# A change to a kernel

A Trainium2 kernel in raw Bass. Each change is traced through the code before it is run; then its result is given, and at the end why.

## The inputs

From the reference program:

~~~python
kernel_name = 'mk_adaln_ffn_d2_seqx_r8_230b3b'
~~~

The reference program's inputs, by name, type and shape:

~~~text
x: float32 [8, 256, 128]
itok_B_0_2: int32 [8]
itok_B_0_8: int32 [8]
L0_cond_W1: float32 [128, 32]
L0_cond_b1: float32 [32]
L0_cond_v: float32 [32]
L0_ffn_gate_weight: float32 [8, 128]
L0_ffn_w1: float32 [8, 512, 128]
L0_ffn_b1: float32 [8, 512]
L0_ffn_w2: float32 [8, 128, 512]
L0_ffn_b2: float32 [8, 128]
L1_cond_W1: float32 [10, 128, 32]
L1_cond_b1: float32 [10, 32]
L1_cond_W2: float32 [10, 32, 128]
L1_cond_b2: float32 [10, 128]
L1_cond_gamma: float32 [10, 128]
L1_cond_beta: float32 [10, 128]
L1_ffn_gate_w: float32 [128, 8]
L1_ffn_w1: float32 [8, 128, 512]
L1_ffn_b1: float32 [8, 512]
L1_ffn_w2: float32 [8, 512, 128]
L1_ffn_b2: float32 [8, 128]
L1_ffn_gamma: float32 [128]
L1_ffn_beta: float32 [128]
~~~

## The kernel

This version passes the check below. Parts that the changes do not touch are left out, as marked.

~~~python
import numpy as np
import concourse.bass as bass
from concourse import mybir
from contextlib import ExitStack
F32 = mybir.dt.float32
F32R = mybir.dt.float32r
BF16 = mybir.dt.bfloat16
F16 = mybir.dt.float16
I32 = mybir.dt.int32
U32 = mybir.dt.uint32
ACT = mybir.ActivationFunctionType
ALU = mybir.AluOpType
# ... lines 13 to 28 left out
WS, XS, HS = 64.0, 16.0, 8.0
XP = 256.0
NR = 8
FULL = [(0, 2), (0, 2)]
AT = {
# ... lines 34 to 78 left out
    "raw": 2.6,
# ... lines 80 to 113 left out
def build_adaln_ffn(nc, t, out):
# ... lines 115 to 131 left out
    with ExitStack() as ctx:
        def sb(name, shape, dt=F32):
            return ctx.enter_context(nc.sbuf_tensor(name, shape, dt))
        def sem(name):
            return ctx.enter_context(nc.semaphore(name))
# ... lines 137 to 197 left out
        xbl = sb("xbl", [128, 512], F16)
        ident16 = sb("ident16", [128, 128], F16)
        h16 = sb("h16", [128, NH, 512], F16)
        l16 = sb("l16", [128, NH, 512], F16)
        scx = nc.dram_tensor("sorted_in", [E * CAP + TS, 2 * D], F16, kind="Internal").ap()
        scy = nc.dram_tensor("sorted_out", [NTL * TS, D], F32, kind="Internal").ap()
        xs = sb("xs", [128, TA, 2 * D], F16)
        n2f = sb("n2f", [128, 4 * D])
        off16 = sb("off16", [128, E], BF16)
        OH = sb("OH", [128, 2, TA, E])
        OB = sb("OB", [128, TA, E], BF16)
        wA = sb("wA", [128, TA, 2])
        triu = sb("triu", [128, 128], BF16)
        oh2 = sb("oh2", [128, 2, 4, E])
        region = sb("region", [128, E])
        zer = sb("zer", [128, ZC * D])
        e8 = sb("e8", [128, 4, E])
        ci = sb("ci", [128, E], I32)
        idx = sb("idx", [128, 2, TA], U32)
        pk2 = sb("pk2", [128, 2, TA])
        idx2 = sb("idx2", [128, 2, TA], U32)
        it256 = sb("it256", [128, NTL])
        cmp_ = sb("cmp_", [128, NTL, E])
        cmp2 = sb("cmp2", [128, NTL, E])
        tef = sb("tef", [128, 2, NTL])
        tei = sb("tei", [128, 3, NTL], I32)
        wraw = sb("wraw", [128, 2, 1024])
        wr = wraw[:, :, :].rearrange("p a n -> p (a n)")
        xr = wr.bitcast(F16)[:, 0:NX * 512].rearrange("p (k z d) -> p k z d", k=NX, z=2)
        xt = sb("xt", [128, NX, 2 * TS], F16)
        yo = sb("yo", [128, NY, 2 * D])
        mo1 = sb("mo1", [128, 2, D])
        mo = sb("mo", [128, 2, D])
        whl = sb("whl", [128, 2 * E * 512], F16)
        wh = whl[:, 0:E * 512].rearrange("p (e n) -> p e n", e=E)
        wl = whl[:, E * 512:2 * E * 512].rearrange("p (e n) -> p e n", e=E)
        w2 = sb("w2", [128, E, 512])
        w2s = w2[:, :, :].rearrange("p e n -> p (e n)").bitcast(F16).rearrange("p (e n) -> p e n", e=E)
        yg = whl[:, :].bitcast(F32)[:, 0:2 * TA * D].rearrange("p (k d) -> p k d", d=D)
        h32 = sb("h32", [128, NH, 512])
        tmp = sb("tmp", [128, NTMP, 512])
        cw1 = sb("cw1", [D, B, A])
        cb1 = sb("cb1", [A, B])
        cw2 = sb("cw2", [128, B, D])
        fgc = sb("fgc", [D, 2])
        hTs = sb("hTs", [128, 512])
        st = sb("st", [128, 4, 6])
        mv = sb("mv", [128, 2, 4, 2])
        rs = sb("rs", [128, 2, 4])
        mhalf = sb("mhalf", [128, 4])
        n1 = sb("n1", [128, 4 * D])
        x2 = sb("x2", [128, 4 * D])
        xn32 = sb("xn32", [128, 512])
        lg = sb("lg", [128, 4, E])
        dd = sb("dd", [128, 4])
        ee = sb("ee", [128, 4])
        base = sb("base", [128, 4])
        wk = sb("wk", [128, 4, 2])
        wo = sb("wo", [128, 2, 4, E])
        c4 = sb("c4", [128, 4, 5])
        mx8 = sb("mx8", [128, 4, 8])
        ix8 = sb("ix8", [128, 4, 8], U32)
        iota8 = sb("iota8", [128, 4, E])
        oh = sb("oh", [128, 2, 4, E])
        cw = sb("cw", [128, 4, E])
        cwT = sb("cwT", [32, 128])
        bank = [ctx.enter_context(nc.psum_tensor(f"bank{i}", [128, 512], F32)) for i in range(8)]
        ld = {}
        def load_sem(name):
            ld[name] = sem("ld_" + name)
            return ld[name]
        s_m1 = sem("s_m1")
        s_g = sem("s_g")
        s_hia = sem("s_hia")
        s_hid = sem("s_hid")
        s_lo = sem("s_lo")
        s_m2 = sem("s_m2")
        s_ysv = sem("s_ysv")
        s_tmp = sem("s_tmp")
        s_tma = sem("s_tma")
        s_acc = sem("s_acc")
        s_w = sem("s_w")
        s_ws = sem("s_ws")
        s_wh = sem("s_wh")
        s_wv = sem("s_wv")
        s_w16h = sem("s_w16h")
        s_w16 = sem("s_w16")
        s_w2b = [sem(f"s_w2b{e}") for e in range(E)]
        s_w2f = sem("s_w2f")
        t_rk = sem("t_rk")
        t_ix = sem("t_ix")
        t_pl = sem("t_pl")
        t_te = sem("t_te")
        t_z = sem("t_z")
        t_zm = sem("t_zm")
        t_sc = sem("t_sc")
        t_xr = [sem(f"t_xr{i}") for i in range(NX)]
        t_tr = sem("t_tr")
        t_xl = sem("t_xl")
        t_yo = sem("t_yo")
        t_ys = [sem(f"t_ys{i}") for i in range(NY)]
        t_yg = [sem(f"t_yg{i}") for i in range(TA)]
        t_mo1 = sem("t_mo1")
        t_mo = sem("t_mo")
        t_moe = sem("t_moe")
        t_b2 = sem("t_b2")
        s_ab = sem("s_ab")
        s_raw = [sem(f"s_raw{i}") for i in range(2)]
        s_G = [sem(f"s_G{i}") for i in range(NGS)]
        s_scr = sem("s_scr0")
        s_scr1 = [sem(f"s_scr1_{g}") for g in range(NG)]
        s_gtb = [sem(f"s_gtb{i}") for i in range(GA)]
        s_out = sem("s_out")
        p_at = sem("p_at")
        p_th = sem("p_th")
        p_sc = sem("p_sc")
        p_v = sem("p_v")
        p_m = sem("p_m")
        p_col = sem("p_col")
        p_pm = sem("p_pm")
        p_ex = sem("p_ex")
        p_po = sem("p_po")
        p_no = sem("p_no")
        p_tr = sem("p_tr")
        p_ev = sem("p_ev")
        p_lg = sem("p_lg")
        p_x = sem("p_x")
        p_row = sem("p_row")
        p_off = sem("p_off")
        p_lc = sem("p_lc")
        p_one = sem("p_one")
        b_cnt = sem("b_cnt")
        b_sum = sem("b_sum")
        b_upd = sem("b_upd")
        b_g = sem("b_g")
        b_gt = sem("b_gt")
        b_ev = sem("b_ev")
        m_h = sem("m_h")
        m_hs = sem("m_hs")
        m_xa = sem("m_xa")
        m_mv = sem("m_mv")
        m_rs = sem("m_rs")
        m_n1 = sem("m_n1")
        m_xh = sem("m_xh")
        m_xs = sem("m_xs")
        m_oh = sem("m_oh")
        m_x2 = sem("m_x2")
        m_mv2 = sem("m_mv2")
        m_rs2 = sem("m_rs2")
        m_n2 = sem("m_n2")
        m_x2T = sem("m_x2T")
        m_nT = sem("m_nT")
        m_u1 = sem("m_u1")
        m_nb = sem("m_nb")
        m_xn = sem("m_xn")
        m_sp = sem("m_sp")
        m_lg = sem("m_lg")
        m_d = sem("m_d")
        m_e = sem("m_e")
        m_dd = sem("m_dd")
        m_cw = sem("m_cw")
        m_cT = sem("m_cT")
        m_cE = sem("m_cE")
        m_one = sem("m_one")
        chain = {"dve": [sem("c_dve"), 0], "pool": [sem("c_pool"), 0], "act": [sem("c_act"), 0]}
        def link(eng, who, ins):
# ... lines 364 to 368 left out
        def at(q, pos, fn):
            Q[q].append((pos, len(Q[q]), fn))
# ... lines 371 to 405 left out
        def after(name, g):
            return PLACE[g].get(name, AT.get(name))
        terms = []
        kept = sorted(range(ND), key=lambda s: (STEPS[s][2], s))
        for s in range(NS0 + E):
            if s >= ND:
                terms.append((unit0(s) + 4 + LAG + AT["term"], "y", s))
            else:
                terms.append((4 * ND + AT["kept0"] + KEPT * kept.index(s), "y", s))
# ... lines 415 to 437 left out
        EX = [-40.0, -39.0, -38.0, -37.0, -36.0, -35.0, -34.0, -33.0]
# ... lines 439 to 472 left out
        for pos, key, free in misc:
            i = 0 if held[0][0] <= held[1][0] else 1
            mb[key] = (6 + i, held[i][1])
            held[i] = (pos + HOLD.get(key[0], 0.8), free)
# ... lines 477 to 548 left out
        def pe_m2(u):
# ... lines 550 to 552 left out
            def fn(pe):
# ... lines 554 to 580 left out
                if not SPLIT[u]:
                    j = FULL[layer].index(c)
# ... lines 583 to 585 left out
                if layer == 0:
                    j = 2 * NF + SPL0.index(c)
# ... lines 588 to 597 left out
        def act_gelu(u):
            kind, v, c = UNITS[u]
            def fn(act):
# ... lines 601 to 605 left out
                if kind == "tile":
                    for k in range(2):
                        last = act.activation(bank[u % 4][:, k * TS:k * TS + TS], bank[u % 4][:, k * TS:k * TS + TS],
                                              ACT.Gelu, bias=b1f[1][:, 2 * c + k:2 * c + k + 4 * (E - 1) + 1][:, bass.ds(r, 1)],
                                              scale=1.0 / (WS * XS))
# ... lines 611 to 614 left out
                act.activation(o, bank[u % 4][:, :],
                               ACT.Gelu if layer else ACT.Gelu_apprx_tanh,
                               bias=b1f[layer][:, e * 4 + c:e * 4 + c + 1],
                               scale=1.0 / (WS * XS) if layer else 1.0 / (WS * XP)).then_inc(s_g, 1)
            return fn
        def hi_part(q, u):
            def fn(eng):
# ... lines 622 to 626 left out
                else:
                    eng.tensor_scalar(dst, bank[u % 4][:, :], HS, None, ALU.mult).then_inc(s_hid, 1)
            return fn
        def lo_part(u):
            def fn(dve):
# ... lines 632 to 636 left out
                dve.scalar_tensor_tensor(l16[:, slot(u), :], bank[u % 4][:, :], HS, h16[:, slot(u), :],
                                         ALU.mult, ALU.subtract).then_inc(s_lo, 1)
# ... lines 639 to 657 left out
        def gated(i, v):
            def fn(dve):
# ... lines 660 to 672 left out
                dve.scalar_tensor_tensor(o, src, b2T[layer][:, e:e + 1], Gs[:, j % NGS, :], ALU.add, ALU.mult)\
# ... lines 674 to 689 left out
                    eng.wait_ge(m_xa, v + 1)
                a = acc[:, g * 512:g * 512 + 512]
                eng.tensor_tensor(a, a, tmp[:, i % NTMP, :], ALU.add).then_inc(s_acc, 1)
            return fn
        def add_moe(i, g):
            def fn(dve):
                dve.wait_ge(t_moe, 4 * g + 4)
                dve.wait_ge(s_ab, g + 1)
                dve.wait_ge(s_acc, i)
                a = acc[:, g * 512:g * 512 + 512]
                dve.tensor_tensor(a, a, bank[mb[("moe", g)][0]][:, :], ALU.add).then_inc(s_acc, 1)
            return fn
        def add_b2(g):
            def fn(dve):
                dve.wait_ge(t_b2, g + 1)
                dve.wait_ge(s_acc, max(done0[g], where[("x2", g)] + 1))
                a = acc[:, g * 512:g * 512 + 512]
                dve.tensor_tensor(a, a, bank[mb[("b2", g)][0]][:, :], ALU.add).then_inc(s_ab, 1)
            return fn
        for g in range(GA):
            at("dve", BP[g] + 0.02, add_b2(g))
        for i, (pos, kind, v) in enumerate(terms):
            if kind == "y":
                at("dve", pos, gated(i, v))
            elif kind == "x2":
                at("act", pos + AT["copied"], copied(i, kind, v))
            else:
                at("dve", pos + 0.05, add_moe(i, v))
                continue
            if i + 1 in done0.values() or (kind == "y" and v >= NS0):
                at("dve", pos + 0.05, add(i, kind, v))
            else:
                at("pool", pos + AT["add"], add(i, kind, v))
        def load_gates(j):
            ti = ys[j]
            s = terms[ti][2]
            layer, e, g, _ = STEPS[s]
            def fn(sp):
                if layer == 0:
                    sp.wait_ge(s_scr, 16)
                else:
                    sp.wait_ge(s_scr1[g], 16)
                if j >= NGS:
                    sp.wait_ge(*in_tmp(ys[j - NGS]))
                src = scr[layer][4 * g:4 * g + 4, e:e + 1, :].rearrange("t e p -> e t p")
                sp.dma_start(Gs[:, j % NGS, :].rearrange("q (t p) -> q t p", t=4),
                             src.to_broadcast([128, 4, 128])).then_inc(s_G[j % NGS], 16)
            return fn
        for j, ti in enumerate(ys):
            s = terms[ti][2]
            pos = terms[ys[j - NGS]][0] + 1.5 if j >= NGS else PG + 2
            if STEPS[s][0] == 1:
                jj = [i for i in ys if STEPS[terms[i][2]][0] == 1].index(ti)
                pos = max(pos, US + 36.2 + 2 * jj if jj < 3 else US + 42.2 + 0.1 * jj)
            at("sp", pos, load_gates(j))
        ORDER16 = [5, 6, 7, 0, 1, 2, 3, 4]
        NL = E
        def w_free(k):
            return -50.0 + 2 * k if k < 4 else -20.0 + 6.0 * (k - 4)
        P16 = 4 * ND + 6 + KEPT * ND + 2.0
        def w_pos(k):
            if k < NL:
                return w_free(k)
            return P16 + W16 * (k - NL)
        def loaded(k):
            return 16 * (k // 2 + 1)
        def raw_read(eng, k):
            if k < NL:
                eng.wait_ge(s_w, k + 1)
                eng.wait_ge(s_wv, k + 1)
            else:
                eng.wait_ge(s_w16, k - NL + 1)
        def load_w(k):
            def fn(sp):
                if k >= 2:
                    raw_read(sp, k - 2)
                src = t["w_0"][:, k, :] if k < NL else t["w_1"][:, ORDER16[k - NL], :]
                sp.dma_start(wraw[:, k % 2, :], src).then_inc(s_raw[k % 2], 16)
            return fn
        def scale_w(k):
# ... lines 770 to 780 stand in the diff
        def high_w(k):
            raw = wraw[:, k % 2, :]
            w2r, w2h, _ = w2_parts(k)
            def by_act(act):
                act.wait_ge(s_ws, k + 1)
                act.activation(wh[:, k, :], raw[:, 0:512], ACT.Copy)
                act.activation(w2h, w2r, ACT.Copy).then_inc(s_wh, 1)
            def by_pool(pool):
                pool.wait_ge(s_ws, k + 1)
                pool.tensor_copy(wh[:, k, :], raw[:, 0:512])
                pool.tensor_copy(w2h, w2r).then_inc(s_wh, 1)
            return by_act if k == 0 else by_pool
        def low_w(k):
            raw = wraw[:, k % 2, :]
            w2r, w2h, w2l = w2_parts(k)
            def fn(pool):
                pool.wait_ge(s_wh, k + 1)
                pool.tensor_tensor(wl[:, k, :], raw[:, 0:512], wh[:, k, :], ALU.subtract).then_inc(s_w, 1)
                if NF:
                    pool.tensor_scalar(w2[:, k, 0:NF * 128], raw[:, 512:512 + NF * 128], HS, None, ALU.mult)
                pool.tensor_tensor(w2l, w2r, w2h, ALU.subtract).then_inc(s_wv, 1)
            return fn
        last_kept = max(where[("y", s)] for s in range(ND))
        def w16_high(k):
            e = ORDER16[k - NL]
            def fn(act):
                act.wait_ge(s_raw[k % 2], loaded(k))
                act.wait_ge(*in_tmp(last_kept))
                act.activation(w16[:, e * 2048:e * 2048 + 1024], wraw[:, k % 2, :], ACT.Copy, scale=WS).then_inc(s_w16h, 1)
            return fn
        def w16_low(k):
            e = ORDER16[k - NL]
            def fn(dve):
                dve.wait_ge(s_w16h, k - NL + 1)
                dve.scalar_tensor_tensor(w16[:, e * 2048 + 1024:e * 2048 + 2048], wraw[:, k % 2, :], WS,
                                         w16[:, e * 2048:e * 2048 + 1024], ALU.mult, ALU.subtract).then_inc(s_w16, 1)
# ... lines 817 to 823 stand in the diff
                at("act", w_pos(k) + AT["w16h"], w16_high(k))
                at("dve", w_pos(k) + AT["w16l"], w16_low(k))
            if k:
                at("sp", -60.0 + k if k < 2 else w_pos(k - 2) + AT["raw"], load_w(k))
        def load_w2b(e):
            def fn(sp):
                if e == 0:
                    sp.wait_ge(s_m2, US)
                raw = t["w_1"][:, e, 512:1024].rearrange("p (c n) -> p c n", c=4)[:, FULL[1][0]:4:2, :]
                sp.dma_start(w2[:, e, 0:256].rearrange("p (c n) -> p c n", c=2), raw).then_inc(s_w2b[e], 16)
            return fn
        def scale_w2b(e):
            def fn(pool):
                pool.wait_ge(s_w2b[e], 16)
                pool.tensor_scalar(w2[:, e, 0:256], w2[:, e, 0:256], WS * HS, None, ALU.mult).then_inc(s_w2f, 1)
            return fn
        for e in range(E):
            at("sp", US + 8.2 + 2.0 * e, load_w2b(e))
            at("pool", US + 14.2 + 2.0 * e, scale_w2b(e))
        for name in ("c0", "c1", "ids", "xtm", "bitc", "ident", "ty", "sel", "identb", "g0"):
            load_sem(name)
        for g in range(NG):
            load_sem(f"x{g}")
        load_sem("mask")
        def load_x(eng, g):
            eng.dma_start(acc[:, g * 512:g * 512 + 512], t["xT"][:, g * 512:g * 512 + 512]).then_inc(ld[f"x{g}"], 16)
        def sp_loads(sp):
            sp.dma_start(w1c[:, :], t["w1c"]).then_inc(ld["c0"], 16)
            load_x(sp, 0)
            load_x(sp, 1)
            sp.wait_ge(ld["x0"], 16)
            sp.dma_start(maskt[:, :, :], t["maskt"].rearrange("k p c -> p k c")).then_inc(ld["mask"], 16)
            load_w(0)(sp)
            sp.dma_start(xtm[:, :, 0:D], t["xtm"]).then_inc(ld["xtm"], 16)
        def pool_loads(pool):
            pool.wait_ge(t_zm, 1)
            pool.dma_start(selr[0:B, :], t["sel"]).then_inc(ld["sel"], 16)
        def sp_loads2(sp):
            sp.dma_start(bitc[:, :], t["bitc"]).then_inc(ld["bitc"], 16)
        def act_loads(act):
            act.dma_start(ids[:, :], t["ids"].rearrange("(a n) -> a n", a=1)).then_inc(ld["ids"], 16)
            act.dma_start(cst[:, :], t["cst"]).then_inc(ld["c1"], 16)
            act.dma_start(ty[:, :], t["ids"][0:B].rearrange("(n a) -> n a", a=1)).then_inc(ld["ty"], 16)
            load_x(act, 2)
            load_x(act, 3)
            act.dma_start(ident[:, :], t["ident"]).then_inc(ld["ident"], 16)
            act.dma_start(identb[:, :], t["identb"]).then_inc(ld["identb"], 16)
            act.dma_start(gw0[:, :], t["gw0"]).then_inc(ld["g0"], 16)
            act.dma_start(b1f[0][:, :], t["b1_0"]).then_inc(ld["g0"], 16)
        at("sp", -100, sp_loads)
        at("sp", -57.5, sp_loads2)
        at("act", -101, act_loads)
        for name in ("bias", "gw1", "fgc", "iota8", "sort", "lang"):
            load_sem(name)
        def sp_consts(sp):
            for i in range(2):
                sp.dma_start(b2T[i][:, :], t[f"b2T_{i}"]).then_inc(ld["bias"], 16)
            sp.dma_start(b2f[:, :], t["b2_1"]).then_inc(ld["bias"], 16)
            sp.dma_start(b1f[1][:, :], t["b1_1"]).then_inc(ld["bias"], 16)
            sp.dma_start(gw1[:, :], t["gw1"]).then_inc(ld["gw1"], 16)
            sp.dma_start(fgc[:, :], t["fgc"]).then_inc(ld["fgc"], 16)
            sp.dma_start(iota8[:, :, :], t["iota8"]).then_inc(ld["iota8"], 16)
            sp.dma_start(triu[:, :], t["triu"]).then_inc(ld["sort"], 16)
            sp.dma_start(it256[:, :], t["it256"]).then_inc(ld["sort"], 16)
            sp.dma_start(region[:, :], t["region"]).then_inc(ld["sort"], 16)
            sp.dma_start(off16[:, :], t["off16"]).then_inc(ld["sort"], 16)
        zr = scx.rearrange("(n p c) d -> n p (c d)", p=128, c=ZC)
        def sp_zero(i):
            def fn(sp):
                if i == 0:
                    sp.wait_ge(t_zm, 3)
                sp.dma_start(zr[i, :, :], zer[:, :].bitcast(F16)).then_inc(t_z, 16)
            return fn
        def sp_lang(b):
            def fn(sp):
                if b == 0:
                    sp.wait_ge(m_one, 3)
                r = sp.value_load(lid[0:1, b:b + 1], min_val=0, max_val=LANGS - 1)
                sp.dma_start(cw1[:, b, :], t["cw1"][bass.ds(r, 1), :, :].rearrange("a p c -> p (a c)")).then_inc(ld["lang"], 16)
                sp.dma_start(cb1[:, b:b + 1], t["cb1"][bass.ds(r, 1), :].rearrange("a p -> p a")).then_inc(ld["lang"], 16)
# ... lines 904 to 911 left out
        def behind(k):
            return w_pos(k - 2) + AT["raw"] + 0.1
# ... lines 914 to 1013 left out
        def norm(b):
            def fn(dve):
# ... lines 1016 to 1021 left out
                ln(dve.tensor_tensor(rr[:, b % 2, 0, :], pb[:, D:512:256],
                                     maskt[:, mask_kind(dve, "dve", b), 512:514].rearrange("p a n -> p (a n)"), ALU.mult))
                ln(dve.reciprocal(rr[:, b % 2, 1, :], rr[:, b % 2, 0, :]))
                for j in range(2):
                    last = dve.tensor_scalar(ptm[:, b % 2, j * 128:j * 128 + 128], pb[:, j * 256:j * 256 + D],
                                             rr[:, b % 2, 1, j:j + 1], None, ALU.mult)
                last.then_inc(p_no, 1)
            return fn
        def xsplit(b):
            def fn(dve):
# ... lines 1032 to 1034 left out
                link(dve, "dve", dve.tensor_scalar(o_h, pT[:, b % 2, :], XP, None, ALU.mult))
                dve.scalar_tensor_tensor(o_l, pT[:, b % 2, :], XP, o_h, ALU.mult, ALU.subtract).then_inc(p_x, 1)
# ... lines 1037 to 1043 left out
        for b in range(B):
# ... lines 1045 to 1048 left out
            at("act", p + PD[2] if b > 1 else EX[4 + b] + 0.5, evac(b))
# ... lines 1050 to 1073 left out
        for b in range(B):
            at("pe", EX[b], exponent(b))
            at("act", EX[b] + 0.45, act_exponent(b))
        at("act", -100, act_prologue)
        def dve_prologue(dve):
# ... lines 1079 to 1083 left out
            dve.tensor_scalar(vz[:, :], vm[:, :], vc[:, 0:1], None, ALU.mult).then_inc(p_v, 1)
# ... lines 1085 to 1087 left out
            for k in range(3):
                last = dve.tensor_scalar(off_t[:, k:k + 1], ty[:, :], float(k), -BIG, ALU.is_equal, ALU.mult)
# ... lines 1090 to 1132 left out
        def bis_update(r):
            def fn(dve):
# ... lines 1135 to 1138 left out
                if r == 0:
                    ln(dve.tensor_scalar(bis[:, 0:1], o[:, 0:1], float(T_POS), None, ALU.is_lt))
                    ln(dve.tensor_scalar(bis[:, 1:2], bis[:, 0:1], -2.0, 1.0, ALU.mult, ALU.add))
                    ln(dve.tensor_scalar(bis[:, 2:3], bis[:, 0:1], float(KTH - T_POS), float(T_POS), ALU.mult, ALU.add))
                    ln(dve.tensor_scalar(L2[:, :], L32[:, :], bis[:, 1:2], None, ALU.mult))
# ... lines 1144 to 1150 left out
                ln(dve.tensor_scalar(inc_i[:, :], bis[:, 3:4], float(2 ** shift), None, ALU.mult))
# ... lines 1152 to 1157 left out
                else:
                    ln(dve.tensor_scalar(bis[:, 4:5], cur_i[:, 0:1].bitcast(F32), bis[:, 1:2], None, ALU.mult))
                    dve.scalar_tensor_tensor(G0[:, :], L32[:, :], bis[:, 4:5], L32[:, :], ALU.is_ge, ALU.mult)\
# ... lines 1161 to 1170 left out
        def gates0_ev(act):
            act.wait_ge(b_gt, 1)
            act.activation(gT0[:, :], bank[mb[("gT0", 0)][0]][:, 0:128], ACT.Copy,
                           scale=1.0 / (WS * HS)).then_inc(b_ev, 1)
# ... lines 1175 to 1180 left out
        def mid(g):
# ... lines 1182 to 1236 left out
            def dve_s1(dve):
# ... lines 1238 to 1243 left out
                for i in range(4):
                    last = dve.scalar_tensor_tensor(n1[:, i * 128:i * 128 + 128], o[:, i * 128:i * 128 + 128], mv[:, 0, i, 0:1],
                                                    gbc[:, 2 * g + i // 2, 0:D], ALU.subtract, ALU.mult)
# ... lines 1247 to 1249 left out
            def dve_s2a(dve):
                dve.wait_ge(m_n1, g + 1)
                dve.wait_ge(m_rs, g + 1)
                dve.tensor_tensor(wide(n1), wide(n1), rs[:, 0, :].unsqueeze(2).to_broadcast([128, 4, D]), ALU.mult)\
# ... lines 1254 to 1268 left out
            def dve_z(dve):
# ... lines 1270 to 1273 left out
                for i in range(4):
                    last = dve.tensor_scalar(n2f[:, i * 128:i * 128 + 128], x2[:, i * 128:i * 128 + 128], mv[:, 1, i, 0:1],
                                             rs[:, 1, i:i + 1], ALU.subtract, ALU.mult)
# ... lines 1277 to 1289 left out
            def dve_rows(dve):
                dve.wait_ge(m_xh, g + 1)
                o = bank[mb[("nb", g)][0]][:, :].rearrange("p (t d) -> p t d", t=4)
                dve.scalar_tensor_tensor(rows_of(1), o, XS, rows_of(0), ALU.mult, ALU.subtract).then_inc(m_xs, 1)
# ... lines 1294 to 1314 left out
            def dve_split(dve):
                dve.wait_ge(m_xn, g + 1)
                link(dve, "dve", dve.tensor_scalar(xbh[:, :], xn32[:, :], XS, None, ALU.mult))
                dve.scalar_tensor_tensor(xbl[:, :], xn32[:, :], XS, xbh[:, :], ALU.mult, ALU.subtract).then_inc(m_sp, 1)
# ... lines 1319 to 1377 left out
            def weights():
# ... lines 1379 to 1390 left out
                def _(dve):
                    return dve.tensor_tensor(shares(1), ee[:, :], shares(0), ALU.mult)
                @part
                def _(dve):
# ... lines 1395 to 1397 left out
                    return dve.tensor_tensor(wo[:, :, :, :], chosen_of(),
                                             w.rearrange("p t k -> p k t").unsqueeze(3).to_broadcast([128, 2, 4, E]), ALU.mult)
# ... lines 1400 to 1407 left out
            def act_cE(act):
# ... lines 1409 to 1411 left out
                act.activation(cwT[:, :], bank[mb[("cT", g)][0]][0:32, 0:128], ACT.Copy,
                               scale=1.0 if g < GA else 1.0 / (WS * HS)).then_inc(m_cE, 1)
# ... lines 1414 to 1468 left out
        def rank(g):
            sl = slice(4 * g, 4 * g + 4)
            def chosen(dve):
                dve.wait_ge(t_rk, g + 1)
                o = bank[mb[("rk", g)][0]][:, 0:4 * E].rearrange("p (t e) -> p t e", e=E)
                return dve.tensor_tensor(oh2[:, :, :, :], OH[:, :, sl, :], o.unsqueeze(1).to_broadcast([128, 2, 4, E]), ALU.mult)
# ... lines 1475 to 1492 left out
        def _(dve):
            dve.tensor_scalar(e8[:, 2, :], e8[:, 0, :], -1.0, float(CAP), ALU.mult, ALU.add)
# ... lines 1495 to 1500 left out
        def _(dve):
            dve.tensor_reduce(tef[:, 0, :], cmp_[:, :, :], AX.X, ALU.add)
            return dve.tensor_tensor(cmp2[:, :, :], cmp_[:, :, :], e8[:, 2:3, :].to_broadcast([128, NTL, E]), ALU.mult)
# ... lines 1504 to 1507 left out
        def _(dve):
            dve.tensor_scalar(tei[:, 0, :], tef[:, 0, :], float(E - 1), 2048.0, ALU.min, ALU.mult)
            dve.tensor_scalar(tei[:, 1, :], tef[:, 0, :], float(E - 1), 4.0, ALU.min, ALU.mult)
# ... lines 1511 to 1525 left out
        def _(dve):
            for k in range(2):
                last = dve.tensor_tensor(OH[:, k, :, :], OH[:, k, :, :], e8[:, 3:4, :].to_broadcast([128, TA, E]), ALU.mult)
# ... lines 1529 to 1555 left out
        def dve_b2(dve):
            dve.wait_ge(ld["bias"], 64)
            for i in range(2):
                last = dve.tensor_scalar(b2T[i][:, :], b2T[i][:, :], WS * HS, None, ALU.mult)
            link(dve, "dve", last)
        at("dve", 50.3, dve_b2)
        def tile(i):
# ... lines 1563 to 1589 left out
            def dve_y(dve):
# ... lines 1591 to 1593 left out
                dve.tensor_scalar(yo[:, i % NY, :], bank[4 + res_of[("tile", i)] % 2][:, 0:2 * D], 1.0 / (WS * HS), None,
                                  ALU.mult).then_inc(t_yo, 1)
# ... lines 1596 to 1617 left out
        def weigh(i):
            def fn(dve):
# ... lines 1620 to 1623 left out
                dve.tensor_scalar(mo1[:, i % 2, :], yg[:, n, :], wA[:, i, 0:1], None, ALU.mult).then_inc(t_mo1, 1)
                dve.wait_ge(t_mo1, i + 1)
                n += 1
                dve.scalar_tensor_tensor(mo[:, i % 2, :], yg[:, n, :], wA[:, i, 1:2], mo1[:, i % 2, :],
                                         ALU.mult, ALU.add).then_inc(t_mo, 1)
# ... lines 1629 to 1786 left out
~~~

## The check

Each version is built for the chip and then run in the instruction-level simulator with its race detector on. The run must end, and the outputs must be finite and agree with the reference within bounds. A version can fail by a data race, a semaphore race, a deadlock, NaN or inf, wrong values, a read of memory that it has not written, or a refusal by the build. The simulator fills memory that was never written with NaN and refuses most reads of bytes that still belong to an earlier tile. The race detector takes semaphore waits and drains, with what follows from them, as order. Queue order serves between TensorE's matmuls and transposes, except in the row-tile case below; on another engine it does not order a compute instruction's write after an earlier compute instruction's read, whatever the distance. It also counts as data races, when nothing orders them, two engines on one PSUM bank and 32-partition quadrant, reads included; two matmuls from different row tiles of one tiling mode into one bank and quadrant; and two Pool instructions in which different Q7 cores both read or both write the same 16 partitions, the cores being counted from each operand's start partition. A wait on an engine's compute instruction covers its earlier compute instructions. Most reads of SBUF or PSUM bytes last written under another tensor's name are refused, padding included.

## Change 1, to the kernel above

~~~diff
--- before.py
+++ after.py
@@ -770,11 +770,12 @@
             def fn(eng):
                 eng.wait_ge(s_raw[k % 2], loaded(k))
                 raw = wraw[:, k % 2, :]
-                if k == 0:
+                if k in SCALED:
                     eng.activation(raw, raw, ACT.Copy, scale=WS).then_inc(s_ws, 1)
                 else:
                     eng.tensor_scalar(raw, raw, WS, None, ALU.mult).then_inc(s_ws, 1)
             return fn
+        SCALED = {0: EX[0] - 0.5, 2: -32.2, 3: 2.5, 4: 7.5, 5: 10.6, 6: 14.5, 7: 17.5}
         def w2_parts(k):
             f, h = NF * 128, (4 - NF) * 128
             return wraw[:, k % 2, 512 + f:1024], w2s[:, k, 2 * f:2 * f + h], w2s[:, k, 2 * f + h:2 * f + 2 * h]
@@ -817,7 +818,7 @@
             return fn
         for k in range(NL + E):
             if k < NL:
-                at("act" if k == 0 else "pool", EX[0] - 0.5 if k == 0 else w_free(k) + 0.1, scale_w(k))
+                at("act" if k in SCALED else "pool", SCALED.get(k, w_free(k) + 0.1), scale_w(k))
                 at("act" if k == 0 else "pool", EX[0] - 0.4 if k == 0 else w_free(k) + 0.2, high_w(k))
                 at("pool", w_free(k) + 0.3, low_w(k))
             else:
~~~

### Trace

1. Hunk 1: `scale_w(k)` picks `activation` for `k in SCALED` (0, 2..7) instead of only k == 0. It touches `wraw[:, k % 2, :]`, `s_raw[k % 2]` and `s_ws`. The `SCALED` dict of queue positions is new. Hunk 2: the scale for k = 2..7 moves from the pool queue to the act queue, at -32.2, 2.5, 7.5, 10.6, 14.5, 17.5. `high_w` and `low_w` keep their queues and positions.

2. Is the new operand form legal? `eng.activation(raw, raw, ACT.Copy, scale=WS)` runs in place on 1024 F32 columns of SBUF, the form k = 0 already takes. ScalarE reads and writes SBUF and evaluates Copy. `SCALED` is defined before the loop that calls `at`, and `scale_w`'s inner function reads it later. No build refusal arises here.

3. Data on `wraw`. For k = 2: `load_w(2)` passes `raw_read(sp, 0)`, that is `s_w >= 1` and `s_wv >= 1`, then `s_raw[0]` reaches 32 = `loaded(2)`. Act waits for 32 and scales, and pool's `high_w(2)` waits `s_ws >= 3`. For k = 7: `loaded(7)` is 64 on `s_raw[1]`, and `load_w(7)` follows `low_w(5)`. The slot's old readers are covered.

4. Counts on `s_ws`. k = 0 comes from act and k = 1 from pool, where scale(1) at -47.9 sits behind `low_w(0)` at -49.7, which waits `s_wh >= 1`. Those two are ordered. Is scale(2) on act ordered behind scale(1) on pool? Its only printed wait is `s_raw[0] >= 32`, and load 2 needs `low_w(0)`, not scale(1). `high_w(1)` waits `s_ws >= 2`, which increments 0 and 2 could meet while scale(1) is unfinished. From these lines alone that is a semaphore race, provided act reaches -32.2 without an ordering wait in the unprinted act functions. Scale(3) needs `load_w(3)`, which needs `s_w >= 2` from `low_w(1)`, so it and the later ones are ordered.

5. Queue positions now. Pool holds scale(1) -47.9, high(1) -47.8, low(1) -47.7, high(2) -45.8, low(2) -45.7, high(3) -43.8, low(3) -43.7, high(4) -19.8, high(5) -13.8, high(6) -7.8, high(7) -1.8. Before the change each high(k) had its scale directly ahead on pool, needing only a load. Now high(2) waits for act at -32.2, high(3) for act at 2.5, high(7) for act at 17.5. The Trainium skill, on PSUM and queues, says that ScalarE and GpSimd queues are strict FIFO, so nothing later on pool starts before the head wait is met.

6. What must act finish before -32.2? `act_exponent(b)` runs at -39.55 to -32.55, then `evac(0)` at EX[4] + 0.5 = -35.5 and `evac(1)` at -34.5. Before 2.5 come `evac(2)` and the first GELUs.

7. Does any of that need pool work queued after -45.8 or -43.8? The bodies of the exponent, mask and `evac` functions are left out. The printed evidence is indirect: `mask_kind(dve, "dve", b)` takes an engine name, so another engine also uses the mask, and a `p_pm` semaphore exists. `w_free` leaves a gap from -44 to -20 and steps of 6 after that, which matter as queue positions only if other pool work sits between. If pool multiplies the mask there, PE's value product waits for pool, `norm` for PE, `evac` for `norm`, act for `evac`, and pool for act: a cycle.

8. Does the cycle need batch 0? If pool's part of attention starts above -45.8, high(2) stops it, act sticks at `evac(0)` and never reaches -32.2, so the race of step 4 is not met. If only later batches use pool, high(3) at -43.8 stops them until act 2.5, behind `evac(2)`; again a cycle, though act would pass -32.2 first.

9. Layer 0 `add` on pool stands behind high(7), which waits for act 17.5. `gated` on DVE needs free slots of the NTMP ring, and NTMP is left out. This tightens the ring, but whether it closes is not decided.

10. Forecast. Two faults stand: an unordered pair of increments on `s_ws` (steps 4 and 8), and a pool queue that waits in front of attention for act work placed behind attention work (steps 5 to 8). Where pool shares the early mask work, the hang comes before the race. The spacing of the pool positions favours that, so a deadlock is expected, with the semaphore race as the next most likely result.

Verdict before the run: it deadlocks (chance of passing: 10 in 100).

### Result

The version failed with a semaphore race.

~~~text
SemaphoreRace: Activation (I-5431) increments semaphore 111:s_ws from 2 to 3 and is not ordered after Pool (I-8395)'s wait for it >= 2, which can be met by Pool (I-8393) (incremented it to 2) and also by this update: on hardware the wait may pass after either.
~~~

## Trying a fix

Step 4 found this fault. Activation I-5431 is `scale_w(2)`, raising `s_ws` from 2 to 3; Pool I-8393 is `scale_w(1)`, and I-8395 is `high_w(1)` waiting for 2. Hunk 2 set it off. The act scale needs a wait for the earlier `s_ws` increments.

~~~diff
--- before.py
+++ after.py
@@ -772,4 +772,6 @@
                 raw = wraw[:, k % 2, :]
                 if k in SCALED:
+                    if k:
+                        eng.wait_ge(s_ws, k)
                     eng.activation(raw, raw, ACT.Copy, scale=WS).then_inc(s_ws, 1)
                 else:
~~~

With `wait_ge(s_ws, 2)`, the third increment follows both increments that the wait of `high_w(1)` counts, which makes it safe. `scale_w(1)` on pool needs only its load and the finished k = 0 work, so this wait closes no cycle. The remaining risk is a deadlock that the race hid: `high_w(3)` at -43.8 still stands on pool before act reaches 2.5, and the SP loads wait for the matching `low_w`. Chance of passing: 50 in 100.

The patched version passed the check.

The run confirms that the added wait cures the race, and it shows no deadlock behind it; the patched version was not run on a chip. The patch keeps every moved scale and gives up only the overlap of `scale_w(2)` with `scale_w(1)`. For k = 3 to 7 the wait looks spare, since the loads and act's own queue already order those scales; no run tested the patch without it. No other printed place needs mending.

## Why change 1 failed

For a wait for at least a count, an increment that the wait did not count is safe when it is ordered after the wait, or after the increments that the wait counted. The message names the first way; the patch supplies the second. In the original kernel the k = 2 scale stood behind `high_w(1)` on the pool queue. Chip harm is unclear: an early wait would let the copy follow the scale on the same Q7 cores.

The trace in hindsight. Step 4 reached the cause: "`high_w(1)` waits `s_ws >= 2`, which increments 0 and 2 could meet". Step 10 then ranked a deadlock above it.

The false steps are 7, 8 and 10: steps 7 and 8 put the cycle as an "if", and step 10 then counted it as a fault that stands. Step 7 took the name `p_pm`, the engine argument of `mask_kind(dve, "dve", b)` and the gap in `w_free` as signs of pool work in attention, and step 8 built on the cycle that this suggested. None of these shows a pool instruction that act needs before -32.2 or 2.5. The printed waits supported only the race, and that should have ranked first.

The patched version keeps every position in `SCALED` and the same pool order, and it ran to the end. So the cycle of steps 5 to 8 and the ring stall asked about in step 9 are not there. Step 5's FIFO blocking is real but closes no cycle. The counts in steps 3 to 5 hold.

To carry over. When some producers of a counting semaphore move to another engine, check for each wait that every later increment is ordered after it, or at least after all the increments that the wait counts, as `wait_ge(s_ws, k)` gives in the patched version. Rank a race that printed waits show above a deadlock that rests on guessed work.
